# Wavelet-weighted two-layer attention tower over 32 images, with expert routing

A Trainium2 kernel in raw Bass, and a series of changes to it. Each change is traced through the code, then its result is given.

Each engine runs its own `Fori(0, NB)` loop over 32 images: SP loads an image into `img`, VectorE splits it into wavelet bands and does the normalisation arithmetic, TensorE does projections, attention products and transposes into the eight banks of `PS`, ScalarE does the activations and stores the tokens, and GpSimd reduces an absolute maximum. A `Signal` holds a semaphore and its number of increments per round, so `wait(eng, i, k)` waits for `i * per + k`. A `Chain` counts an engine's own steps in the same way, for results that the same engine reads next. `out_stored` grows by 32 per round from two output DMAs, and `image_read` by one per round from the level-0 subtract. After the loops a tail ranks the kept gates, runs the routed experts in 24 rounds and rewrites eight rows of the last image.

## The inputs

The reference program's inputs, by name, type and shape:

~~~text
x: float32 [32, 256, 256, 1]
cls_tok: float32 [1, 1, 256]
L0_tok_Wa: float32 [1024, 1]
L0_tok_ba: float32 [1]
L0_tok_Wd1: float32 [3072, 3]
L0_tok_bd1: float32 [3]
L0_tok_Wd2: float32 [12288, 3]
L0_tok_bd2: float32 [3]
L0_tok_Wd3: float32 [49152, 3]
L0_tok_bd3: float32 [3]
L0_attn_wq: float32 [1024, 256]
L0_attn_wk: float32 [256, 256]
L0_attn_wv: float32 [256, 256]
L0_attn_wo: float32 [256, 1024]
L0_attn_q_norm_w: float32 [1024]
L0_attn_k_norm_w: float32 [256]
L0_ffn_weight: float8_e4m3fn [256, 256]
L0_ffn_weight_scale: float32 []
L0_ffn_bias: float32 [256]
L1_attn_w_qkv: float32 [768, 256]
L1_attn_w_proj: float32 [256, 256]
L1_attn_b_proj: float32 [256]
L1_attn_q_gamma: float32 [16]
L1_attn_q_beta: float32 [16]
L1_attn_k_gamma: float32 [16]
L1_attn_k_beta: float32 [16]
L1_ffn_w_gate: float32 [8, 256]
L1_ffn_w1: float32 [8, 256, 128]
L1_ffn_w2: float32 [8, 128, 256]
L1_ffn_w3: float32 [8, 256, 128]
L1_ffn_sw1: float32 [256, 256]
L1_ffn_sw2: float32 [256, 256]
L1_ffn_sw3: float32 [256, 256]
L1_ffn_expert_bias: float32 [8]
~~~

## The kernel

This version passes the check below. Parts that the changes do not touch are left out, as marked.

~~~python
from contextlib import ExitStack
import numpy as np
import concourse.bass as bass
from concourse import mybir
ALU = mybir.AluOpType
ACT = mybir.ActivationFunctionType
F32 = mybir.dt.float32
BF16 = mybir.dt.bfloat16
U8 = mybir.dt.uint8
I32 = mybir.dt.int32
AX_X = mybir.AxisListType.X
ABSMAX = bass.bass_isa.ReduceOp.absmax
P = 128
NB = 32
T = 257
TP = T + 1
C = 2
TT = 86
TILES = [(0, 86), (86, 86), (172, 85)]
H = 16
KV = 4
WINDOW = 128
NE = 8
HID = 128
NCOL = NB * 3
# ... lines 26 to 31 left out
MASKED = -1e30
SLOPES = [float(np.float32(np.float32(2.0 ** (-8.0 / H)) ** np.float32(n + 1))) for n in range(H)]
class Signal:
    def __init__(self, sem, per):
        self.sem, self.per = sem, per
    def wait(self, eng, i, k):
        eng.wait_ge(self.sem, i * self.per + k)
class Chain:
    def __init__(self, eng, sem, per, i):
        self.eng, self.sem, self.per, self.i, self.n = eng, sem, per, i, 0
    def mark(self, ins):
        self.n += 1
        ins.then_inc(self.sem, 1)
    def sync(self):
        self.eng.wait_ge(self.sem, self.i * self.per + self.n)
    def step(self, ins):
        self.mark(ins)
        self.sync()
    def end(self):
        assert self.n == self.per, (self.n, self.per)
def build_tower(nc, a, out):
    with ExitStack() as ctx:
        def sb(name, shape, dt=F32):
            return ctx.enter_context(nc.sbuf_tensor("t_" + name, shape, dt))
        def sem(name):
            return ctx.enter_context(nc.semaphore(name))
        def signal(name, per):
            return Signal(sem(name), per)
        PS = ctx.enter_context(nc.psum_tensor("PS", [P, 8, 512], F32))
        loads = []
        def table(name, shape, dt=F32):
            t = sb(name, shape, dt)
            loads.append((t, a[name]))
            return t
# ... lines 66 to 85 left out
        wscale = table("wscale", [P, 10])
        ident = table("ident", [P, P])
        block16 = table("block16", [P, P])
        rotate = table("rotate", [P, P])
# ... lines 90 to 106 left out
        wmean = sb("wmean", [P, C, 32])
        img = sb("img", [P, 512])
        lohi = sb("lohi", [P, 2, 256])
        coef = sb("coef", [P, 504])
# ... lines 111 to 151 left out
        zz = sb("zz", [P, 4, T])
        osb = sb("osb", [TT, 3, 256])
        lg = sb("lg", [TT, NCOL, NE])
        tables_loaded = sem("tables_loaded")
# ... lines 156 to 158 left out
        image_loaded = sem("image_loaded")
        image_read = signal("image_read", 1)
        dots_ready = signal("dots_ready", 1)
        logits_summed = signal("logits_summed", 1)
# ... lines 163 to 174 left out
        qk0_copied = signal("qk0_copied", 12)
        qk0_squared = signal("qk0_squared", 12)
        qk0_sums = signal("qk0_sums", 1)
        qk0_guess = signal("qk0_guess", 1)
# ... lines 179 to 223 left out
        out_copied = signal("out_copied", 3)
        out_stored = sem("out_stored")
        dve_chain = sem("dve_chain")
        act_chain = sem("act_chain")
        def inside(host, at, shape):
            names = " ".join("abcd"[:len(shape)])
            sizes = {"abcd"[n]: shape[n] for n in range(len(shape))}
            return host[0:TT, at:at + int(np.prod(shape))].rearrange(f"p ({names}) -> p {names}", **sizes)
# ... lines 232 to 260 left out
        accT = sb("accT", [P, 64])
        r8 = osb[0:8, 0, :]
        table_hidden = signal("table_hidden", 1)
        hidden_copied = sem("hidden_copied")
        u64_loaded = sem("u64_loaded")
        pairs_stored = sem("pairs_stored")
        pair_dram = nc.dram_tensor("pair_hidden", (NE, NE, 2, HID), F32, kind="Internal").ap()
        counts_ready = sem("counts_ready")
        counts_summed = sem("counts_summed")
        onehots_ready = signal("onehots_ready", 1)
        onehots_turned = signal("onehots_turned", 1)
        turned_copied = signal("turned_copied", 1)
        routed_up = signal("routed_up", 1)
        routed_exp = signal("routed_exp", 1)
        routed_h = signal("routed_h", 1)
        routed_added = signal("routed_added", 1)
        acc_copied = sem("acc_copied")
        acc_turned = sem("acc_turned")
        accT_ready = sem("accT_ready")
        routed_out = sem("routed_out")
        rows_loaded = sem("rows_loaded")
        rows_ready = sem("rows_ready")
        rows_stored = sem("rows_stored")
        tail_chain = sem("tail_chain")
        SETUP_DVE = 29
        SETUP_ACT = 4
        DVE_STEPS = 113
        ACT_STEPS = 6
        ROUNDS = NCOL // 4
        def wait_next(eng, count, signal):
            eng.reg_add(count, count, 1)
            eng.wait_ge(tables_loaded, 16 * len(loads))
            eng.wait_ge(signal.sem, count)
        block = ctx.enter_context(nc.Block())
        @block.sync
        def _(sp):
            for t, src in loads:
                sp.dma_start(t if isinstance(t, bass.AP) else t[:], src).then_inc(tables_loaded, 16)
            with sp.Fori(0, NB) as i:
                image_read.wait(sp, i, 0)
                sp.dma_start(img[:, :], a["x"][bass.ds(i, 1), :, :].rearrange("a p n -> (a p) n"))\
                    .then_inc(image_loaded, 16)
            sp.wait_ge(images_done, 1)
            sp.dma_start(ew1[:, :, :], a["ew1"]).then_inc(experts_loaded, 16)
            sp.dma_start(ew3, a["ew3"].rearrange("p c n -> p c n")).then_inc(experts_loaded, 16)
            sp.dma_start(ew2, a["ew2"]).then_inc(experts_loaded, 16)
            sp.wait_ge(hidden_copied, 2)
            sp.dma_start(pair_dram, u8sb).then_inc(pairs_stored, 16)
            sp.wait_ge(pairs_stored, 16)
            sp.dma_start(u64[:, :], pair_dram.rearrange("e g s n -> (e g) (s n)")).then_inc(u64_loaded, 16)
            sp.wait_ge(out_stored, 32 * NB)
            sp.dma_start(r8, out[NB - 1, 0:8, :]).then_inc(rows_loaded, 16)
            sp.wait_ge(rows_ready, 1)
            sp.dma_start(out[NB - 1, 0:8, :], r8).then_inc(rows_stored, 16)
            sp.wait_ge(rows_stored, 16)
        @block.gpsimd
        def _(pool):
            n_ln = pool.alloc_register("n_ln")
            pool.reg_mov(n_ln, 0)
            with pool.Fori(0, NB) as i:
                wait_next(pool, n_ln, ln_done[1])
                pool.partition_all_reduce(amax[:, :, :], xn[:, :, :], P, ABSMAX).then_inc(absmax_done.sem, 1)
        @block.tensor
        def _(pe):
            def mm(o, l, r, start=True, stop=True, loose=False):
                return pe.matmul(o, l, r, start=start, stop=stop, skip_group_check=loose)
            pe.wait_ge(tables_loaded, 16 * len(loads))
            pe.wait_ge(dve_setup, SETUP_DVE)
            pe.wait_ge(act_setup, SETUP_ACT)
            n_rec = pe.alloc_register("n_rec")
            pe.reg_mov(n_rec, 0)
            with pe.Fori(0, NB) as i:
                def layernorm(n, src):
                    h_ready.wait(pe, i, n + 1)
                    for c in range(C):
                        m = mm(PS[:, 6, 0:T], ones256[:, :], src[:, c, :], c == 0, c == C - 1)
                    m.then_inc(ln_mean.sem, 1)
                    ln_squared.wait(pe, i, n + 1)
                    for c in range(C):
                        m = mm(PS[:, 7, 0:T], ones256[:, :], csq[:, c, :], c == 0, c == C - 1)
                    m.then_inc(ln_var.sem, 1)
                    ln_done[n].wait(pe, i, 1)
                dots_ready.wait(pe, i, 1)
                mm(PS[:, 0, 0:10], ones[:, :], dots[:, :]).then_inc(logits_summed.sem, 1)
                wait_next(pe, n_rec, rec_ready)
                for r in range(8):
                    m = pe.transpose(PS[0:64, 1 + r // 4, (r % 4) * P:(r % 4 + 1) * P],
                                     rec[:, 168 + 64 * r:168 + 64 * (r + 1)], ident[:, :])
                m.then_inc(rec_turned.sem, 1)
                layernorm(0, h0)
                for n in range(12):
                    w, j = (wq0, n) if n < 8 else (wk0, n - 8)
                    if n >= 6:
                        qk0_copied.wait(pe, i, n - 5)
                    for c in range(C):
                        m = mm(PS[:, n % 6, 0:T], w[:, c, j * P:(j + 1) * P], xn[:, c, :], c == 0, c == C - 1)
                    m.then_inc(qk0_proj.sem, 1)
                for t, (t0, tn) in enumerate(TILES):
                    qk0_copied.wait(pe, i, 7 + t)
                    for c in range(C):
                        m = mm(PS[0:tn, t, 0:256], xn[:, c, t0:t0 + tn], wv0[:, c, :], c == 0, c == C - 1)
                    m.then_inc(v0_proj.sem, 1)
                qk0_squared.wait(pe, i, 12)
                for n in range(12):
                    first, last = n in (0, 8), n in (7, 11)
                    m = mm(PS[:, 6 + n // 8, 0:T], (ones1024 if n < 8 else ones512)[:, :], sq[:, n, :], first, last)
                m.then_inc(qk0_sums.sem, 1)
                qk0_bf16.wait(pe, i, 2)
                v0_ready.wait(pe, i, 3)
                for h in range(H):
                    half, j, g = slice(64 * (h % 2), 64 * (h % 2) + 64), h // 2, h // 4
                    if h >= 4:
                        rowmax0.wait(pe, i, h - 3)
                    for (t0, tn), (k0, kn), kc in zip(TILES, KR0, KC0):
                        m = mm(PS[0:tn, h % 4, kc:kc + kn], qkb[half, j, t0:t0 + tn],
                               qkb[half, 8 + g, k0:k0 + kn])
                    m.then_inc(rough0.sem, 1)
                rowmax0.wait(pe, i, H)
                for t, (t0, tn) in enumerate(TILES):
                    m = pe.transpose(PS[0:H, 6, t0:t0 + tn], mtok[0:tn, t, :], ident[0:tn, 0:tn])
                m.then_inc(max0_turned.sem, 1)
                shift0_ready.wait(pe, i, 1)
                def score0(h):
                    half, j, g = slice(64 * (h % 2), 64 * (h % 2) + 64), h // 2, h // 4
                    if h >= 3:
                        biased0.wait(pe, i, h - 2)
                    for t in range(3):
                        (q0, qn), c0 = QR0[t], QC0[t]
                        mm(PS[0:TT, h % 3, c0:c0 + qn], qk[half, 8 + g, t * TT:(t + 1) * TT],
                           qk[half, j, q0:q0 + qn], True, False)
                        m = mm(PS[0:TT, h % 3, c0:c0 + qn], pick[:, h, :], shift[:, q0:q0 + qn], False, True)
                    m.then_inc(scores0.sem, 1)
                score0(0)
                score0(1)
                for h in range(H):
                    probs0.wait(pe, i, h + 1)
# ... lines 397 to 445 left out
                for t, (t0, tn) in enumerate(TILES):
                    m = pe.transpose(PS[0:H, 6, t0:t0 + tn], mtok[0:tn, t, :], ident[0:tn, 0:tn])
                m.then_inc(max1_turned.sem, 1)
                shift1_ready.wait(pe, i, 1)
                def score1(h):
                    c, r, par = h // 8, 32 * (h % 8 // 2), h % 2
                    if h >= 2:
                        probs1.wait(pe, i, h - 1)
                    for t in range(3):
                        bank = 3 * (h % 2) + t
                        mm(PS[0:TT, bank, 0:T], k1[r:r + 32, par, c, t * TT:(t + 1) * TT],
                           qr[r:r + 32, c, :], True, False)
                        m = mm(PS[0:TT, bank, 0:T], pick[:, h, :], shift[:, :], False, True)
                    m.then_inc(scores1.sem, 1)
                def context1(g):
                    probs1.wait(pe, i, 4 * g + 4)
                    if g >= 2:
                        z_ready.wait(pe, i, g - 1)
                    for t, (_, tn) in enumerate(TILES):
                        for k in range(4):
                            h = 4 * g + k
                            m = mm(PS[32 * k:32 * k + 32, 6 + g % 2, 0:T], v1x[0:tn, t, h, :],
                                   pr1[0:tn, h % 8, t, :], t == 0, t == 2)
                    m.then_inc(pv1.sem, 1)
# ... lines 470 to 494 left out
                for t, (t0, tn) in enumerate(TILES):
# ... lines 496 to 498 left out
                    for c in range(C):
                        m = mm(PS[0:tn, 5 + t, c * P:(c + 1) * P], h3[:, c, t0:t0 + tn], ident[:, :],
                               False, c == C - 1, loose=True)
                    m.then_inc(out_tok.sem, 1)
                gates_kept.wait(pe, i, 2)
                out_copied.wait(pe, i, 3)
                m = None
            pe.transpose(PS[0:64, 0, 0:P], ident[:, 0:64], ident[:, :]).then_inc(images_done, 1)
            pe.wait_ge(experts_loaded, 48)
            for s, w in enumerate((ew1, ew3)):
                for b in range(2):
                    for c in range(C):
                        m = mm(PS[0:8, 2 * s + b, 0:512], xn[:, c, 0:8], w[:, c, 512 * b:512 * (b + 1)],
                               c == 0, c == C - 1)
            m.then_inc(table_hidden.sem, 1)
            pe.wait_ge(counts_ready, 1)
            mm(PS[:, 4, 0:NE], ones[0:TT, :], cnt[0:TT, :]).then_inc(counts_summed, 1)
            pe.wait_ge(u64_loaded, 16)
            pe.wait_ge(hidden_copied, 2)
            n_onehots = pe.alloc_register("n_onehots")
            pe.reg_mov(n_onehots, 0)
            with pe.Fori(0, ROUNDS) as r:
                wait_next(pe, n_onehots, onehots_ready)
                for n in range(8):
                    m = pe.transpose(PS[0:64, 4 + n // 4, (n % 4) * TT:(n % 4 + 1) * TT], ohw[:, n, :],
                                     ident[0:TT, 0:TT])
                m.then_inc(onehots_turned.sem, 1)
                turned_copied.wait(pe, r, 1)
                for n in range(8):
                    m = mm(PS[0:TT, n // 2, 256 * (n % 2):256 * (n % 2) + 256], oht[:, n * TT:(n + 1) * TT],
                           u64[:, :])
                m.then_inc(routed_up.sem, 1)
                routed_h.wait(pe, r, 1)
                for n in range(8):
                    m = mm(PS[0:64, 6, 0:HID], oh[:, n, :], hs[:, n, :], n == 0, n == 7)
                m.then_inc(routed_added.sem, 1)
            pe.wait_ge(acc_copied, ROUNDS + 1)
            pe.transpose(PS[:, 4, 0:64], acct[:, :], ident[0:64, 0:64]).then_inc(acc_turned, 1)
            pe.wait_ge(accT_ready, 1)
            turned = accT[:, :].rearrange("p (e g) -> p g e", g=NE)
            for g in range(NE):
                m = mm(PS[0:8, 5, 0:256], turned[:, g, :], ew2[:, g, :], g == 0, g == NE - 1)
            m.then_inc(routed_out, 1)
        @block.scalar
        def _(act):
            A = nc.scalar.activation
            act.wait_ge(tables_loaded, 16 * len(loads))
            A(h0[:, :, 0:1], clst[:, :].rearrange("p (c a) -> p c a", a=1), ACT.Copy).then_inc(act_setup, 1)
            A(gb1[:, 0:1], gb1[:, 0:1], ACT.Copy, scale=0.25).then_inc(act_setup, 1)
            A(gb1[:, 2:3], gb1[:, 2:3], ACT.Copy, scale=0.25).then_inc(act_setup, 1)
            A(qkw0[:, 0:8], qkw0[:, 0:8], ACT.Copy, scale=0.125).then_inc(act_setup, 1)
            act.wait_ge(act_setup, SETUP_ACT)
            act.wait_ge(dve_setup, SETUP_DVE)
            with act.Fori(0, NB) as i:
                ch = Chain(act, act_chain, ACT_STEPS, i)
                def layernorm(n):
                    ln_centred.wait(act, i, n + 1)
                    A(csq[:, :, :], cen[:, :, :], ACT.Square).then_inc(ln_squared.sem, 1)
                    ln_var.wait(act, i, n + 1)
                    ch.step(A(rs[:, 0, :], PS[:, 7, 0:T], ACT.Ln, bias=eps[:, 0:1]))
                    A(rs[:, 0, :], rs[:, 0, :], ACT.Exp, scale=-0.5).then_inc(ln_guess.sem, 1)
                logits_shifted.wait(act, i, 1)
                A(e10[:, :], z10[:, :], ACT.Exp).then_inc(weights_exp.sem, 1)
                layernorm(0)
                for n in range(12):
                    qk0_copied.wait(act, i, n + 1)
                    A(sq[:, n, :], qk[:, n, 0:T], ACT.Square).then_inc(qk0_squared.sem, 1)
                for t, (_, tn) in enumerate(TILES):
                    v0_proj.wait(act, i, t + 1)
                    A(vx[0:tn, t, :, 64:128], PS[0:tn, t, 0:256].rearrange("p (g d) -> p g d", g=KV), ACT.Copy)\
                        .then_inc(v0_ready.sem, 1)
                qk0_sums.wait(act, i, 1)
                ch.step(A(rs[:, 0:2, :], PS[:, 6:8, 0:T], ACT.Ln, bias=eps[:, 1:2]))
                A(rs[:, 0:2, :], rs[:, 0:2, :], ACT.Exp, scale=-0.5).then_inc(qk0_guess.sem, 1)
                qk0_ready.wait(act, i, 8)
                A(qkb[:, 0:8, :], qk[:, 0:8, 0:T], ACT.Copy).then_inc(qk0_bf16.sem, 1)
                qk0_ready.wait(act, i, 12)
                A(qkb[:, 8:12, :], qk[:, 8:12, 0:T], ACT.Copy).then_inc(qk0_bf16.sem, 1)
                max0_turned.wait(act, i, 1)
                A(shift[0:H, :], PS[0:H, 6, 0:T], ACT.Copy, scale=-1.0).then_inc(shift0_ready.sem, 1)
                for h in range(H):
                    biased0.wait(act, i, h + 1)
                    if h >= 3:
                        pv0.wait(act, i, h - 2)
                    A(pr0[:, h % 3, :], pre[:, h % 2, :], ACT.Exp).then_inc(probs0.sem, 1)
# ... lines 584 to 586 left out
                A(sq[:, 0:4, :], PS[:, 0:4, 0:T], ACT.Square).then_inc(qk1_squared.sem, 1)
                qk1_var.wait(act, i, 1)
                ch.step(A(rs[:, :, :], PS[:, 4:8, 0:T], ACT.Ln, bias=eps[:, 1:2]))
                A(rs[:, :, :], rs[:, :, :], ACT.Exp, scale=-0.5).then_inc(qk1_guess.sem, 1)
                qk1_normed.wait(act, i, 1)
                for n in range(2):
                    A(u1[:, 2 * n:2 * n + 2, :], u1[:, 2 * n:2 * n + 2, :], ACT.Identity,
                      bias=gb1[:, 2 + n:3 + n]).then_inc(qk1_beta.sem, 1)
                for t, (_, tn) in enumerate(TILES):
                    v1_proj.wait(act, i, t + 1)
                    A(v1x[0:tn, t, :, 0:16], PS[0:tn, 4 + t, 0:256].rearrange("p (h d) -> p h d", h=H), ACT.Copy)\
                        .then_inc(v1_ready.sem, 1)
                rope_done.wait(act, i, 1)
                A(q1b[:, :, 0:T], qr[:, 0:2, :], ACT.Copy).then_inc(k1_ready.sem, 1)
                for par in range(2):
                    A(k1b[:, par, :, :], qr[:, 2:4, :], ACT.Copy, scale=parity[:, par:par + 1])\
                        .then_inc(k1_ready.sem, 1)
                    A(k1[:, par, :, 0:T], qr[:, 2:4, :], ACT.Copy, scale=parity[:, par:par + 1])\
                        .then_inc(k1_ready.sem, 1)
                max1_turned.wait(act, i, 1)
                A(shift[0:H, :], PS[0:H, 6, 0:T], ACT.Copy, scale=-1.0).then_inc(shift1_ready.sem, 1)
                for h in range(H):
                    scores1.wait(act, i, h + 1)
                    if h >= 8:
                        pv1.wait(act, i, h // 4 - 1)
                    A(pr1[0:TT, h % 8, :, :], PS[0:TT, 3 * (h % 2):3 * (h % 2) + 3, 0:T], ACT.Exp)\
                        .then_inc(probs1.sem, 1)
                    if h % 4 == 2 and h > 4:
                        g = h // 4 - 1
                        pv1.wait(act, i, g + 1)
                        A(zz[:, g, :], PS[:, 6 + g % 2, 0:T], ACT.Copy).then_inc(z_ready.sem, 1)
                pv1.wait(act, i, 4)
                A(zz[:, 3, :], PS[:, 7, 0:T], ACT.Copy).then_inc(z_ready.sem, 1)
                layernorm(3)
                up_done.wait(act, i, 1)
                A(csq[:, :, :], PS[:, 1:3, 0:T], ACT.Exp, scale=-1.0).then_inc(silu_exp.sem, 1)
                act.wait_ge(out_stored, i * 32)
                for t, (_, tn) in enumerate(TILES):
                    out_tok.wait(act, i, t + 1)
                    A(osb[0:tn, t, :], PS[0:tn, 5 + t, 0:256], ACT.Copy).then_inc(out_copied.sem, 1)
                out_copied.wait(act, i, 3)
                o = out[bass.ds(i, 1), :, :]
                act.dma_start(o[:, 0:2 * TT, :].rearrange("a (t p) d -> p (a t) d", p=TT), osb[:, 0:2, :])\
                    .then_inc(out_stored, 16)
                act.dma_start(o[:, 2 * TT:T, :].rearrange("a p d -> p (a d)"), osb[0:85, 2, :])\
                    .then_inc(out_stored, 16)
                ch.end()
            table_hidden.wait(act, 0, 1)
            for s in range(2):
                A(u8sb[:, :, s, :], PS[0:8, 2 * s:2 * s + 2, :].rearrange("p b (g n) -> p (b g) n", n=HID),
                  ACT.Copy).then_inc(hidden_copied, 1)
            logits_shifted.wait(act, NB, 1)
            A(prob[:, :, :], rt[:, :, :], ACT.Exp).then_inc(weights_exp.sem, 1)
            with act.Fori(0, ROUNDS) as r:
                routed_up.wait(act, r, 1)
                A(he[:, :, :], PS[0:TT, 0:4, :].rearrange("p b (n s d) -> p (b n) s d", n=2, s=2)[:, :, 0, :],
                  ACT.Exp, scale=-1.0).then_inc(routed_exp.sem, 1)
        @block.vector
        def _(dve):
            V = nc.vector
            n_setup = [0]
            def setup(ins):
                n_setup[0] += 1
                ins.then_inc(dve_setup, 1)
            def settled():
                dve.wait_ge(dve_setup, n_setup[0])
            setup(V.memset(ones[:, :], 1.0))
            setup(V.memset(ones256[:, :], 1.0 / 256))
            setup(V.memset(ones1024[:, :], 1.0 / 1024))
            setup(V.memset(ones512[:, :], 1.0 / 512))
            setup(V.memset(eps[:, 0:1], 1e-5))
            setup(V.memset(eps[:, 1:2], 1e-6))
            setup(V.memset(vx[:, :, :, :], 0.0))
            setup(V.memset(v1x[:, :, :, :], 1.0))
            setup(V.memset(shift[:, :], 0.0))
            setup(V.memset(qk[:, :, T:TP], 0.0))
            setup(V.memset(k1[:, :, :, T:TP], 0.0))
            setup(V.memset(q1b[:, :, T:TP], 0.0))
            setup(V.memset(lg[:, :, :], 0.0))
            settled()
            setup(V.memset(vx[:, :, :, 0:64], 1.0))
            setup(V.memset(vx[:, :, :, 128:192], 1.0))
            dve.wait_ge(tables_loaded, 16 * len(loads))
            w8x = [sq[:, 2 * n:2 * n + 2, 0:256] for n in range(4)]
            w8i, w8m, w8f, w8g = w8x[0].bitcast(I32), w8x[1].bitcast(I32), w8x[2], w8x[3]
            setup(V.tensor_copy(w8i[:, :, :], w8[:, :, :]))
            settled()
            setup(V.tensor_scalar(w8m[:, :, :], w8i[:, :, :], 127, None, ALU.bitwise_and))
            settled()
            setup(V.tensor_scalar(w8i[:, :, :], w8i[:, :, :], 128, 24, ALU.bitwise_and, ALU.logical_shift_left))
            setup(V.tensor_copy(w8f[:, :, :], w8m[:, :, :]))
            settled()
            setup(V.tensor_scalar(w8m[:, :, :], w8m[:, :, :], 20, None, ALU.logical_shift_left))
            setup(V.tensor_scalar(w8f[:, :, :], w8f[:, :, :], 8.0, 2.0 ** -9, ALU.min, ALU.mult))
            settled()
            setup(V.tensor_scalar(w8g[:, :, :], w8m[:, :, :].bitcast(F32), 2.0 ** 120, None, ALU.mult))
            settled()
            setup(V.tensor_tensor(w8f[:, :, :], w8f[:, :, :], w8g[:, :, :], op=ALU.max))
            settled()
            setup(V.tensor_tensor(w8m[:, :, :], w8f[:, :, :].bitcast(I32), w8i[:, :, :], op=ALU.bitwise_or))
            settled()
            setup(V.tensor_copy(w8b[:, :, :], w8m[:, :, :].bitcast(F32)))
            wh = wqk1[:, :, :].rearrange("p c (h d) -> p c h d", d=16)
# ... lines 690 to 697 left out
            settled()
            dve.wait_ge(act_setup, SETUP_ACT)
            def over(row, n):
                return row.unsqueeze(1).broadcast_to([P, n, T])
            n_rough = dve.alloc_register("n_rough")
            dve.reg_mov(n_rough, 0)
            with dve.Fori(0, NB) as i:
                ch = Chain(dve, dve_chain, DVE_STEPS, i)
                def newton(n, sums, which, last):
                    ch.step(V.scalar_tensor_tensor(nt[:, 0:n, :], sums, eps[:, which:which + 1], rs[:, 0:n, :],
                                                   ALU.add, ALU.mult))
                    ch.step(V.scalar_tensor_tensor(nt[:, 0:n, :], nt[:, 0:n, :], -0.5, rs[:, 0:n, :],
                                                   ALU.mult, ALU.mult))
                    ch.step(V.scalar_tensor_tensor(rs[:, 0:n, :], nt[:, 0:n, :], 1.5, rs[:, 0:n, :],
                                                   ALU.add, ALU.mult))
                def layernorm(n, src, done):
                    ln_mean.wait(dve, i, n + 1)
                    V.tensor_tensor(cen[:, :, :], src[:, :, :], over(PS[:, 6, 0:T], C), op=ALU.subtract)\
                        .then_inc(ln_centred.sem, 1)
                    ln_guess.wait(dve, i, n + 1)
                    newton(1, PS[:, 7:8, 0:T], 0, None)
                    V.tensor_tensor(xn[:, :, :], cen[:, :, :], over(rs[:, 0, :], C), op=ALU.mult)\
                        .then_inc(done.sem, 1)
                dve.wait_ge(image_loaded, i * 16 + 16)
                x0 = img[:, :]
                rows = 8
                for lev in range(3):
                    n = [128, 32, 8][lev]
                    half = rows // 2
                    v = x0.rearrange("p (n e) -> p n e", e=2)
                    lo, hi = lohi[:, 0, 0:2 * n], lohi[:, 1, 0:2 * n]
                    ch.mark(V.tensor_tensor(lo, v[:, :, 0], v[:, :, 1], op=ALU.add))
                    sub = V.tensor_tensor(hi, v[:, :, 0], v[:, :, 1], op=ALU.subtract)
                    if lev == 0:
                        sub.then_inc(image_read.sem, 1)
                        ch.sync()
                        image_read.wait(dve, i, 1)
                    else:
                        ch.step(sub)
                    c0 = [0, 384, 480][lev]
                    a0 = [0, 128, 160][lev]
                    lo = lo.rearrange("p (r e n) -> p r e n", r=half, e=2)
                    hi = hi.rearrange("p (r e n) -> p r e n", r=half, e=2)
                    def sub_of(t, at):
                        return t[:, at:at + n].rearrange("p (r n) -> p r n", r=half)
                    ch.mark(V.tensor_tensor(sub_of(avg, a0), lo[:, :, 0], lo[:, :, 1], op=ALU.add))
                    ch.mark(V.tensor_tensor(sub_of(coef, c0), lo[:, :, 0], lo[:, :, 1], op=ALU.subtract))
                    ch.mark(V.tensor_tensor(sub_of(coef, c0 + n), hi[:, :, 0], hi[:, :, 1], op=ALU.add))
                    ch.step(V.tensor_tensor(sub_of(coef, c0 + 2 * n), hi[:, :, 0], hi[:, :, 1], op=ALU.subtract))
                    x0 = avg[:, a0:a0 + n]
                    rows = half
                for k, (c0, n) in enumerate([(480, 24), (384, 96), (0, 384)]):
                    for o in range(3):
                        ch.step(V.tensor_tensor_reduce(
                            out=dotx[:, 0:n], in0=coef[:, c0:c0 + n], in1=wdet[:, o, c0:c0 + n], scale=1.0,
                            scalar=0.0, op0=ALU.mult, op1=ALU.add, accum_out=dots[:, 3 * k + o:3 * k + o + 1]))
                V.tensor_tensor_reduce(out=dotx[:, 0:8], in0=avg[:, 160:168], in1=wdet[:, 0, 504:512], scale=1.0,
                                       scalar=0.0, op0=ALU.mult, op1=ALU.add, accum_out=dots[:, 9:10])\
                    .then_inc(dots_ready.sem, 1)
                logits_summed.wait(dve, i, 1)
                ch.step(V.tensor_tensor(z10[:, :], PS[:, 0, 0:10], dscale[:, :], op=ALU.mult))
                ch.step(V.tensor_tensor(z10[:, :], z10[:, :], dbias[:, :], op=ALU.add))
                z9 = z10[:, 0:9].rearrange("p (l o) -> p l o", o=3)
                ch.mark(V.tensor_reduce(mx3[:, :], z9, axis=AX_X, op=ALU.max))
                ch.step(V.tensor_scalar(z10[:, 9:10], z10[:, 9:10], -1.0, None, ALU.mult))
                V.tensor_tensor(z9, z9, mx3[:, :].unsqueeze(2).broadcast_to([P, 3, 3]), op=ALU.subtract)\
                    .then_inc(logits_shifted.sem, 1)
                weights_exp.wait(dve, i, 1)
                e9 = e10[:, 0:9].rearrange("p (l o) -> p l o", o=3)
                ch.mark(V.tensor_reduce(s4[:, 0:3], e9, axis=AX_X, op=ALU.add))
                ch.step(V.tensor_scalar(s4[:, 3:4], e10[:, 9:10], 1.0, None, ALU.add))
                ch.step(V.reciprocal(s4[:, :], s4[:, :]))
                ch.mark(V.tensor_copy(e10[:, 9:10], s4[:, 3:4]))
# ... lines 771 to 776 left out
                    def band(s):
                        return coef[:, c0 + s * n:c0 + (s + 1) * n].rearrange("p (r n) -> p r n", r=rows)
# ... lines 779 to 812 left out
                newton(2, PS[:, 6:8, 0:T], 1, None)
                qk0_squared.wait(dve, i, 12)
                for n in range(12):
                    V.scalar_tensor_tensor(qk[:, n, 0:T], qk[:, n, 0:T], qkw0[:, n:n + 1], rs[:, n // 8, :],
# ... lines 817 to 825 left out
                def normalise0(h):
                    pv0.wait(dve, i, h + 1)
                    v0, s0 = (0, 64) if h % 2 == 0 else (64, 0)
                    b = 3 + h % 3
                    ch.step(V.reciprocal(rr[v0:v0 + 64, :], PS[s0:s0 + 64, b, 0:T]))
                    V.tensor_tensor(y0[v0:v0 + 64, h // 2, :], PS[v0:v0 + 64, b, 0:T], rr[v0:v0 + 64, :],
                                    op=ALU.mult).then_inc(y0_ready.sem, 1)
# ... lines 833 to 897 left out
            def mark(ins):
                steps[0] += 1
                ins.then_inc(tail_chain, 1)
            def step(ins):
                mark(ins)
                dve.wait_ge(tail_chain, steps[0])
            def per_expert(x):
                return x.unsqueeze(2).broadcast_to([TT, NCOL, NE])
            gates_kept.wait(dve, NB - 1, 2)
            step(V.tensor_reduce(r1[:, :], lg[:, :, :], axis=AX_X, op=ALU.max))
            V.tensor_tensor(rt[:, :, :], lg[:, :, :], per_expert(r1[:, :]), op=ALU.subtract)\
                .then_inc(logits_shifted.sem, 1)
            weights_exp.wait(dve, NB, 1)
            step(V.tensor_reduce(r1[:, :], prob[:, :, :], axis=AX_X, op=ALU.add))
            step(V.reciprocal(r1[:, :], r1[:, :]))
# ... lines 913 to 919 left out
            def rank(score, count, scratch, width):
                for k in range(width):
                    for lo, hi, op in ((0, k, ALU.is_gt), (k + 1, width, ALU.is_ge)):
                        if lo < hi:
                            rival = score[:, :, k:k + 1].broadcast_to([TT, NCOL, hi - lo])
                            step(V.tensor_tensor(scratch[:, :, lo:hi], rival, score[:, :, lo:hi], op=op))
                            step(V.tensor_tensor(count[:, :, lo:hi], count[:, :, lo:hi], scratch[:, :, lo:hi],
                                                 op=ALU.add))
# ... lines 928 to 956 left out
            ONES = onehot[:, :, :, :].rearrange("p n s e -> p (n s) e")
            WGT = weight[:, :, :].rearrange("p n s -> p (n s)")
# ... lines 959 to 988 left out
def tables():
    import ml_dtypes
    k = np.arange(P)
    t = {"ident": np.eye(P, dtype=np.float32)}
    t["block16"] = (k[:, None] // 16 == k[None, :] // 16).astype(np.float32) / 16
    rot = np.zeros((P, P), np.float32)
# ... lines 995 to 1022 left out
    p, col = np.arange(TT)[:, None], np.arange(NCOL)[None, :]
    token = (NB - 1 - col // 3) * T + (col % 3) * TT + p
    t["pos"] = np.stack([2 * token, 2 * token + 1], -1).astype(np.float32)
    t["valid"] = ((col % 3) * TT + p < T).astype(np.float32)
    level = np.array([8, 8, 8, 4, 4, 4, 2, 2, 2, 8], np.float32)
    t["dscale"] = np.tile(1 / level, (P, 1)).astype(np.float32)
    t["wscale"] = np.tile(1 / level ** 2, (P, 1)).astype(np.float32)
    return t
def blocks(x, rows, cols):
    lead = x.shape[:-2]
    n = len(lead)
    y = x.reshape(*lead, 32, rows, 4, cols)
    return y.transpose(*range(n), n + 2, n, n + 1, n + 3).reshape(*lead, P, rows * cols)
def halves(w):
    return w.reshape(C, P, -1).transpose(1, 0, 2)
def layout(d):
# ... lines 1039 to 1056 left out
    r["gb1"] = np.stack([np.tile(d["L1_attn_" + n], 8) for n in ("q_gamma", "k_gamma", "q_beta", "k_beta")], 1)
# ... lines 1058 to 1063 left out
    r["ebias"] = np.tile(d["L1_ffn_expert_bias"][None], (P, 1))
# ... lines 1065 to 1073 left out
    r["dbias"] = np.tile(bias[None], (P, 1))
    return r
def kernel(**inputs):
# ... lines 1077 to 1082 left out
    aps = {k: nc.dram_tensor(f"in_{k}", arrays[f"in_{k}"].shape, mybir.dt.from_np(arrays[f"in_{k}"].dtype),
                             kind="ExternalInput").ap() for k in data}
    out = nc.dram_tensor("out_tokens", (NB, T, 256), F32, kind="ExternalOutput").ap()
# ... lines 1086 to 1089 left out
~~~

## The check

Each version is built for the chip and then run in the instruction-level simulator with its race detector on. The run must end, and the outputs must be finite and agree with the reference within bounds. A version can fail by a data race (a PSUM bank conflict among them), a semaphore race, a deadlock, NaN or inf, wrong values, a read of memory that it has not written, or a refusal by the build. The simulator fills memory that was never written with NaN and refuses most reads of bytes that still belong to an earlier tile.

## Change 1, to the kernel above

~~~diff
--- before.py
+++ after.py
@@ -297,7 +297,7 @@
             for t, src in loads:
                 sp.dma_start(t if isinstance(t, bass.AP) else t[:], src).then_inc(tables_loaded, 16)
             with sp.Fori(0, NB) as i:
-                image_read.wait(sp, i, 0)
+                image_read.wait(sp, i, 1)
                 sp.dma_start(img[:, :], a["x"][bass.ds(i, 1), :, :].rearrange("a p n -> (a p) n"))\
                     .then_inc(image_loaded, 16)
             sp.wait_ge(images_done, 1)
@@ -308,7 +308,7 @@
             sp.dma_start(pair_dram, u8sb).then_inc(pairs_stored, 16)
             sp.wait_ge(pairs_stored, 16)
             sp.dma_start(u64[:, :], pair_dram.rearrange("e g s n -> (e g) (s n)")).then_inc(u64_loaded, 16)
-            sp.wait_ge(out_stored, 32 * NB)
+            sp.wait_ge(out_stored, 32 * NB + 32)
             sp.dma_start(r8, out[NB - 1, 0:8, :]).then_inc(rows_loaded, 16)
             sp.wait_ge(rows_ready, 1)
             sp.dma_start(out[NB - 1, 0:8, :], r8).then_inc(rows_stored, 16)
@@ -620,7 +620,7 @@
                 layernorm(3)
                 up_done.wait(act, i, 1)
                 A(csq[:, :, :], PS[:, 1:3, 0:T], ACT.Exp, scale=-1.0).then_inc(silu_exp.sem, 1)
-                act.wait_ge(out_stored, i * 32)
+                act.wait_ge(out_stored, i * 32 + 32)
                 for t, (_, tn) in enumerate(TILES):
                     out_tok.wait(act, i, t + 1)
                     A(osb[0:tn, t, :], PS[0:tn, 5 + t, 0:256], ACT.Copy).then_inc(out_copied.sem, 1)
@@ -650,6 +650,7 @@
                 ins.then_inc(dve_setup, 1)
             def settled():
                 dve.wait_ge(dve_setup, n_setup[0])
+            V.memset(img[:, :], 0.0).then_inc(image_read.sem, 1)
             setup(V.memset(ones[:, :], 1.0))
             setup(V.memset(ones256[:, :], 1.0 / 256))
             setup(V.memset(ones1024[:, :], 1.0 / 1024))
@@ -731,7 +732,7 @@
                     if lev == 0:
                         sub.then_inc(image_read.sem, 1)
                         ch.sync()
-                        image_read.wait(dve, i, 1)
+                        image_read.wait(dve, i, 2)
                     else:
                         ch.step(sub)
                     c0 = [0, 384, 480][lev]
~~~

The change makes `image_read` and `out_stored` waits expect one more round of increments, and adds a vector-engine `V.memset` of `img` that increments `image_read` once. Two things are to be checked: whether `out_stored` can reach `i * 32 + 32` before the scalar engine issues round `i`'s stores, and whether every `image_read` wait matches a count that includes the memset's increment.

`out_stored` receives 16 from each of the two `act.dma_start` calls at the end of a round, so rounds 0 to `i - 1` supply 32·i. The new `act.wait_ge(out_stored, i * 32 + 32)` stands before the copies into `osb`, and both calls stand after those copies on the same engine. In round 0 the count is 0, the wait asks for 32, and those 32 lie behind it.

`image_read` receives 1 from `V.memset(img[:, :], 0.0)` and 1 per round from the level-0 `sub`. Load `i` asks for `i + 1`, the memset and `i` subtracts; VectorE asks for `i + 2` after subtract `i`. Both counts are met exactly.

ScalarE stays parked, so `out_copied` stays 0 and TensorE stops at `out_copied.wait(pe, i, 3)`. In round 1 VectorE needs `logits_summed` at 2, from a matmul of TensorE's round 1, and the image loads stall behind VectorE. SP's `32 * NB + 32` against 32·NB is a second unreachable count, but it stands behind `images_done`, which follows TensorE's loop. The kernel deadlocks in round 0.

Verdict: it deadlocks.

Result: the version deadlocked.

~~~text
DeadlockException: Deadlock detected!
simulate(): machine quiescent with 7 timeline(s) still parked — deadlock:
  Core 0: ACT waits for an instruction of its own.
  The program has branches, so an instruction said to be still to come may never run.
  Core 0: ACT is stuck at I-1249 (EventSemaphore, just before kernel.py:626): out_stored (Sem173) is 0 and must be >= 32. ACT I-1260 (DMACopy, kernel.py:629) would add 16, but comes 5 instructions after this wait, on the same engine; 1 more instruction would add to it.
  Core 0: PL is stuck at I-124 (PartitionAllReduce, kernel.py:322): ln1_done (Sem119) is 1 and must be >= 2. DVE I-1895 (TensorTensor, kernel.py:720) adds 1 on each pass of its loop, and DVE is stuck in that loop at I-1421.
[cut]
~~~

## Change 2, to the kernel above

~~~diff
--- before.py
+++ after.py
@@ -620,7 +620,7 @@
                 layernorm(3)
                 up_done.wait(act, i, 1)
                 A(csq[:, :, :], PS[:, 1:3, 0:T], ACT.Exp, scale=-1.0).then_inc(silu_exp.sem, 1)
-                act.wait_ge(out_stored, i * 32)
+                act.wait_ge(out_stored, i * 32 + 32)
                 for t, (_, tn) in enumerate(TILES):
                     out_tok.wait(act, i, t + 1)
                     A(osb[0:tn, t, :], PS[0:tn, 5 + t, 0:256], ACT.Copy).then_inc(out_copied.sem, 1)
~~~

The change raises the scalar engine's wait on `out_stored`, ahead of its copies into `osb`, from `i * 32` to `i * 32 + 32`. Two things are to be checked: whether increments issued before that wait in round `i` can bring `out_stored` to `i * 32 + 32`, and whether every earlier store from `osb` has finished reading before the copies overwrite it.

Each round ends with two `act.dma_start` calls, and each adds 16 to `out_stored`. On ScalarE the order within a round is `act.wait_ge(out_stored, i * 32 + 32)`, three copies into `osb`, `out_copied.wait(act, i, 3)`, then the two stores. Earlier rounds supply 2·16·i = 32·i. In round 0 that is 0 against 32, and the missing 32 belong to stores that the same engine issues after the wait.

The stores that read `osb` before round `i`'s copies are those of rounds 0 to `i - 1`, and their full counts total 32·i. A value of `i * 32 + 32` includes them all, so no copy could overwrite bytes still being read; but it also demands the stores of data that these copies have yet to write.

ScalarE therefore never reaches its copies, and `out_copied` stays 0. TensorE stops at `out_copied.wait(pe, i, 3)` in round 0. VectorE can get no further in round 1 than `logits_summed` at 2, which TensorE's round 1 would supply. SP stops at load 3, which asks `image_read` for 3 when two subtracts have run. The kernel deadlocks.

Verdict: it deadlocks.

Result: the version deadlocked.

~~~text
DeadlockException: Deadlock detected!
simulate(): machine quiescent with 7 timeline(s) still parked — deadlock:
  Core 0: ACT waits for an instruction of its own.
  The program has branches, so an instruction said to be still to come may never run.
  Core 0: ACT is stuck at I-1247 (EventSemaphore, just before kernel.py:626): out_stored (Sem173) is 0 and must be >= 32. ACT I-1258 (DMACopy, kernel.py:629) would add 16, but comes 5 instructions after this wait, on the same engine; 1 more instruction would add to it.
  Core 0: PL is stuck at I-122 (PartitionAllReduce, kernel.py:322): ln1_done (Sem119) is 1 and must be >= 2. DVE I-1890 (TensorTensor, kernel.py:719) adds 1 on each pass of its loop, and DVE is stuck in that loop at I-1416.
[cut]
~~~

## Change 3, to the kernel above

~~~diff
--- before.py
+++ after.py
@@ -308,7 +308,7 @@
             sp.dma_start(pair_dram, u8sb).then_inc(pairs_stored, 16)
             sp.wait_ge(pairs_stored, 16)
             sp.dma_start(u64[:, :], pair_dram.rearrange("e g s n -> (e g) (s n)")).then_inc(u64_loaded, 16)
-            sp.wait_ge(out_stored, 32 * NB)
+            sp.wait_ge(out_stored, 32 * NB + 32)
             sp.dma_start(r8, out[NB - 1, 0:8, :]).then_inc(rows_loaded, 16)
             sp.wait_ge(rows_ready, 1)
             sp.dma_start(out[NB - 1, 0:8, :], r8).then_inc(rows_stored, 16)
@@ -731,7 +731,7 @@
                     if lev == 0:
                         sub.then_inc(image_read.sem, 1)
                         ch.sync()
-                        image_read.wait(dve, i, 1)
+                        image_read.wait(dve, i, 2)
                     else:
                         ch.step(sub)
                     c0 = [0, 384, 480][lev]
~~~

The change raises the sync engine's final `out_stored` wait to `32 * NB + 32` and the vector engine's `image_read` wait from count 1 to 2. Two things are to be checked: whether the increments of `out_stored` total at least `32 * NB + 32`, and whether `image_read` can reach `i + 2` while the vector engine waits in round `i`.

Two `act.dma_start` calls per round add 16 each to `out_stored`, and ScalarE runs `NB` = 32 rounds: 2·16·32 = 1024. SP's wait on `out_stored` now asks for `32 * NB + 32` = 1056, so it falls 32 short. That wait stands after `images_done` and `hidden_copied`, however, and both follow the image loops.

`image_read` has one increment per round, from the level-0 `sub`, so after round `i`'s subtract it stands at `i + 1`. `image_read.wait(dve, i, 2)` asks for `i + 2` directly behind that subtract. In round 0 the count is 1 against 2, and the next increment is the subtract of round 1, which VectorE issues only after passing this wait.

VectorE thus waits on itself, in the first level of the first image, ahead of `dots_ready`. TensorE stops at `dots_ready.wait(pe, i, 1)`, ScalarE stops at `logits_shifted.wait(act, i, 1)`, and SP issues load 1 and then parks load 2, which needs a count of 2. `images_done` is never posted, so SP never reaches the `out_stored` wait whose total is short. The kernel deadlocks in round 0.

Verdict: it deadlocks.

Result: the version deadlocked.

~~~text
DeadlockException: Deadlock detected!
simulate(): machine quiescent with 15 timeline(s) still parked — deadlock:
  Core 0: DVE waits for an instruction of its own.
  The program has branches, so an instruction said to be still to come may never run.
  Core 0: DVE is stuck at I-1345 (TensorTensor, kernel.py:743): image_read (Sem105) is 1 and must be >= 2. DVE I-1336 (TensorTensor, kernel.py:730) adds 1 on each pass of its loop, and DVE is stuck in that loop at I-1345.
  Core 0: ACT is stuck at I-967 (Activation, kernel.py:561): logits_shifted (Sem108) is 0 and must be >= 1. DVE I-1429 (TensorTensor, kernel.py:763) would add 1, but comes 58 inst
~~~

## Change 4, to the kernel above

~~~diff
--- before.py
+++ after.py
@@ -352,11 +352,13 @@
                     w, j = (wq0, n) if n < 8 else (wk0, n - 8)
                     if n >= 6:
                         qk0_copied.wait(pe, i, n - 5)
+                        qk0_squared.wait(pe, i, n - 5)
                     for c in range(C):
                         m = mm(PS[:, n % 6, 0:T], w[:, c, j * P:(j + 1) * P], xn[:, c, :], c == 0, c == C - 1)
                     m.then_inc(qk0_proj.sem, 1)
                 for t, (t0, tn) in enumerate(TILES):
                     qk0_copied.wait(pe, i, 7 + t)
+                    qk0_squared.wait(pe, i, 7 + t)
                     for c in range(C):
                         m = mm(PS[0:tn, t, 0:256], xn[:, c, t0:t0 + tn], wv0[:, c, :], c == 0, c == C - 1)
                     m.then_inc(v0_proj.sem, 1)
~~~

The change adds tensor-engine waits on `qk0_squared` beside the existing `qk0_copied` waits, before the later query/key projections and the value projections. Two things are to be checked: whether each `ACT.Square` awaited can complete without a projection that the tensor engine issues only after that wait, and whether the counts `n - 5` and `7 + t` agree with `qk0_squared`'s twelve increments per round.

ScalarE issues `A(sq[:, n, :], qk[:, n, 0:T], ACT.Square)` behind `qk0_copied.wait(act, i, n + 1)`. Before projection `n` TensorE awaits `n - 5` squares, numbers 0 to `n - 6`, the last of which needs `qk0_copied` at `n - 5` within the round. TensorE's line just above awaits that same count, so the copies are already there. ScalarE is not held earlier either: TensorE has passed `ln_done[n].wait(pe, i, 1)` for layer norm 0, and VectorE posts that only after `ln_guess`, the increment of ScalarE's last activation before the squares. The value projections await squares 0 to `6 + t`, at most number 8, and all twelve projections are issued by then. No awaited square depends on later TensorE work.

`qk0_squared` is `signal("qk0_squared", 12)`, and ScalarE's loop posts twelve per round in ascending `n`. The thresholds are `12i + 1` to `12i + 6`, then `12i + 7` to `12i + 9`, below the existing `qk0_squared.wait(pe, i, 12)`. Earlier rounds contribute exactly 12·i, so each threshold names a square of this round. The added waits only tighten the order, and each is satisfiable.

Verdict: it passes the check.

Result: the version passed the check.
